# A change to a kernel

A Trainium2 kernel in Tile. Each change is traced through the code before it is run; then its result is given, and at the end why.

## The reference

~~~python
import numpy as np
import jax
import jax.numpy as jnp
def _softmax(x, axis=-1):
    return jax.nn.softmax(x, axis=axis)
def _gelu(x):
    return jax.nn.gelu(x, approximate=True)
def _silu(x):
    return jax.nn.silu(x)
def _sigmoid(x):
    return jax.nn.sigmoid(x)
def _layernorm(x, axis=-1, eps=1e-05):
    m = jnp.mean(x, axis=axis, keepdims=True)
    v = jnp.var(x, axis=axis, keepdims=True)
    return (x - m) / jnp.sqrt(v + eps)
def _scatter_add(tgt, idx, src, axis=0):
    return tgt.at[idx].add(src)
def _segment_sum(src, seg, n):
    return jax.ops.segment_sum(src, seg, n)
kernel_name = 'mk_sandwich_d1_jaxref_r8_67650f'
def setup_inputs(seed: int=0):
    np.random.seed(seed)
    _w = jnp.asarray
    def _L0_attn_setup():
        import jax, jax.numpy as jnp
        import numpy as np
        B, T, C = (4, 512, 256)
        key = jax.random.key(seed)
        k0, k1, k2, k3 = jax.random.split(key, 4)
        s = 0.02
        x = jax.random.normal(k0, (B, T, C), jnp.float32)
        W_act = jax.random.normal(k1, (C, 2 * C), jnp.float32) * s
        W_val = jax.random.normal(k2, (C, C), jnp.float32) * s
        W_rec = jax.random.normal(k3, (C, 2 * C), jnp.float32) * s
        return {'x': x, 'W_act': W_act, 'W_val': W_val, 'W_rec': W_rec}
    _L0_attn_in = _L0_attn_setup()
    def _L0_ffn_setup():
        import jax, jax.numpy as jnp
        import numpy as np
        B, S, H = (2, 64, 256)
        E, I, K = (64, 176, 6)
        NS = 2
        SH_I = I * NS
        key = jax.random.key(seed)
        ks = jax.random.split(key, 6)
        s = 0.02
        return {'hidden_states': jax.random.normal(ks[0], (B, S, H), jnp.float32), 'gate_w': jax.random.normal(ks[1], (E, H), jnp.float32) * s, 'experts_w1': jax.random.normal(ks[2], (E, I, H), jnp.float32) * s, 'experts_w2': jax.random.normal(ks[3], (E, H, I), jnp.float32) * s, 'shared_gate_up': jax.random.normal(ks[4], (2 * SH_I, H), jnp.float32) * s, 'shared_down': jax.random.normal(ks[5], (H, SH_I), jnp.float32) * s}
    _L0_ffn_in = _L0_ffn_setup()
    _d = {'L0_attn_x': _L0_attn_in['x'], 'L0_attn_W_act': _L0_attn_in['W_act'], 'L0_attn_W_val': _L0_attn_in['W_val'], 'L0_attn_W_rec': _L0_attn_in['W_rec'], 'L0_ffn_gate_w': _L0_ffn_in['gate_w'], 'L0_ffn_experts_w1': _L0_ffn_in['experts_w1'], 'L0_ffn_experts_w2': _L0_ffn_in['experts_w2'], 'L0_ffn_shared_gate_up': _L0_ffn_in['shared_gate_up'], 'L0_ffn_shared_down': _L0_ffn_in['shared_down']}
    _x0 = _d['L0_attn_x']
    _d['L0_attn_x'] = jax.random.normal(jax.random.fold_in(jax.random.key(seed), 1), (2, 512, 256), dtype=_x0.dtype)
    del _x0
    return _d
def reference(L0_attn_x, L0_attn_W_act, L0_attn_W_val, L0_attn_W_rec, L0_ffn_gate_w, L0_ffn_experts_w1, L0_ffn_experts_w2, L0_ffn_shared_gate_up, L0_ffn_shared_down):
    def _L0_attn_ref(x, W_act, W_val, W_rec):
        import jax, jax.numpy as jnp
        import numpy as np
        B, T, C = (4, 512, 256)
        Bx, Tx, Cx = x.shape
        shifted = jnp.concatenate([jnp.zeros_like(x[:, :1]), x[:, :-1]], axis=1)
        ct = jnp.concatenate([shifted, x], axis=-1)
        xv = jax.nn.sigmoid(jax.nn.relu(jnp.einsum('btk,ck->btc', ct, W_act)))
        z = xv.reshape(Bx, Tx, Cx // 2, 2)
        re, im = (z[..., 0], z[..., 1])
        mag = jnp.sqrt(re * re + im * im)
        m = jax.lax.cummax(mag, axis=1)
        re, im = (re / m, im / m)
        def cmul(a, b):
            ar, ai = a
            br, bi = b
            return (ar * br - ai * bi, ar * bi + ai * br)
        re_p, im_p = jax.lax.associative_scan(cmul, (re, im), axis=1)
        kv = jnp.stack([re_p, im_p], axis=-1).reshape(Bx, Tx, Cx)
        r = jax.nn.sigmoid(jax.nn.relu(jnp.einsum('btk,ck->btc', ct, W_rec)))
        return jnp.einsum('btk,ck->btc', kv, W_val) * r ** 4
    def _L0_ffn_ref(hidden_states, gate_w, experts_w1, experts_w2, shared_gate_up, shared_down):
        import jax, jax.numpy as jnp
        import numpy as np
        B, S, H = (2, 64, 256)
        E, I, K = (64, 176, 6)
        NS = 2
        SH_I = I * NS
        orig_shape = hidden_states.shape
        x = hidden_states.reshape(-1, orig_shape[-1])
        router_logits = x @ gate_w.T
        probs = jax.nn.softmax(router_logits, axis=-1)
        topk_w, topk_idx = jax.lax.top_k(probs, K)
        topk_w = topk_w / jnp.sum(topk_w, axis=-1, keepdims=True)
        combine = jnp.sum(jax.nn.one_hot(topk_idx, E, dtype=x.dtype) * topk_w[..., None], axis=1)
        h = jax.nn.silu(jnp.einsum('th,eih->tei', x, experts_w1))
        y = jnp.einsum('tei,ehi->teh', h, experts_w2)
        routed_out = jnp.einsum('teh,te->th', y, combine)
        gu = x @ shared_gate_up.T
        g, u = jnp.split(gu, 2, axis=-1)
        shared_out = jax.nn.silu(g) * u @ shared_down.T
        return (routed_out + shared_out).reshape(orig_shape)
    x = L0_attn_x
    x = x + _layernorm(_L0_attn_ref(_layernorm(x, axis=-1), L0_attn_W_act, L0_attn_W_val, L0_attn_W_rec), axis=-1)
    x = x + _layernorm(_L0_ffn_ref(_layernorm(x, axis=-1), L0_ffn_gate_w, L0_ffn_experts_w1, L0_ffn_experts_w2, L0_ffn_shared_gate_up, L0_ffn_shared_down), axis=-1)
    return x
_drawn_inputs = setup_inputs
def setup_inputs(seed=0):
    import zlib
    import numpy as np
    out = dict(_drawn_inputs(seed))
    spreads = {}
    factors = {}
    for name, (base, spread) in spreads.items():
        noise = np.random.default_rng([zlib.crc32(name.encode()), seed]).standard_normal(out[name].shape)
        drawn = base * np.exp(spread * noise) if base else spread * noise
        out[name] = jnp.asarray(drawn.astype(out[name].dtype))
    for name, factor in factors.items():
        out[name] = (out[name] * factor).astype(out[name].dtype)
    return out
~~~

## The kernel

This version passes the check below.

~~~python
from contextlib import ExitStack
from itertools import cycle
import concourse.bass as bass
import concourse.tile as tile
from concourse import mybir
from concourse.bass import ts
from concourse.masks import make_identity
from concourse._compat import with_exitstack
F32 = mybir.dt.float32
BF16 = mybir.dt.bfloat16
I32 = mybir.dt.int32
U32 = mybir.dt.uint32
AF = mybir.ActivationFunctionType
ALU = mybir.AluOpType
AX = mybir.AxisListType
P = 128
B, T, C = 2, 512, 256
NT = B * T
NTT = NT // P
TPB = T // P
KC = C // P
E, I, TOPK = 64, 176, 6
IB = I - P
SH = 352
EPS = 1e-5
SH_CHUNKS = [(0, 128), (128, 128), (256, 96)]
CAP = NT
NOV = NT * TOPK // P
FLOAT = 1
G = 2
NG = E // G
DEST = C + E
ROW = DEST + E
WROW = 2 * I + C
HALF = P // 2
SEL = 131072.0
MAGIC = 12582912.0
NEG = -3.0e38
GONE = -3.3e38
FAR = 1048576.0
ORDERED = {mybir.EngineType.PE, mybir.EngineType.DVE, mybir.EngineType.Activation, mybir.EngineType.SP}
SYNC = mybir.DependencyInfo(mybir.DependencyClass.Sync, mybir.DependencyReason.DATA)
@with_exitstack
def block_kernel(ctx: ExitStack, tc, x, w_act, w_rec, w_val, gate, wa, wb, wb_one, sh_gu, sh_dn, out):
    nc = tc.nc
    const = ctx.enter_context(tc.tile_pool(name="const", bufs=1))
    data = ctx.enter_context(tc.tile_pool(name="data", bufs=1))
    stat = ctx.enter_context(tc.tile_pool(name="stat", bufs=4))
    FIRST, SECOND = 11, 8
    PAIR = G * WROW + C
    wpool = ctx.enter_context(tc.tile_pool(name="wpool", bufs=FIRST))
    arena = data.tile([P, SECOND * PAIR], F32, name="arena")
    carved = 0
    def carve(*shape):
        nonlocal carved
        size = 1
        for d in shape:
            size *= d
        assert carved + size <= SECOND * PAIR
        names = [f"d{i}" for i in range(len(shape))]
        t = arena[:, carved : carved + size].rearrange(
            f"p ({' '.join(names)}) -> p {' '.join(names)}", **dict(zip(names, shape))
        )
        carved += size
        return t
    dram = ctx.enter_context(tc.tile_pool(name="dram", bufs=1, space=bass.MemoryType.DRAM))
    ps = ctx.enter_context(tc.tile_pool(name="ps", bufs=6, space=bass.MemoryType.PSUM))
    mix_stack = ExitStack()
    work = mix_stack.enter_context(tc.tile_pool(name="work", bufs=2))
    mix = mix_stack.enter_context(tc.tile_pool(name="mix", bufs=1))
    x_sb = data.tile([P, NTT, C], F32, name="x_sb")
    w_act_sb = carve(4, C)
    w_rec_sb = carve(4, C)
    r4 = carve(NTT, C)
    for i in range(0, NTT, 2):
        nc.sync.dma_start(
            x_sb[:, i : i + 2, :],
            x[i // TPB, (i % TPB) * P : (i % TPB + 2) * P].rearrange("(i p) c -> p i c", p=P),
        )
        if i == 0:
            nc.sync.dma_start(w_act_sb, w_act.rearrange("(k p) c -> p k c", p=P))
    nc.sync.dma_start(w_rec_sb, w_rec.rearrange("(k p) c -> p k c", p=P))
    xnT = mix.tile([P, KC, B, T + 1], F32, name="xnT")
    w_val_sb = const.tile([P, 2, C], F32, name="w_val_sb")
    nc.sync.dma_start(w_val_sb, w_val.rearrange("r p c -> p r c"))
    gate_sb = const.tile([P, KC, E], F32, name="gate_sb")
    nc.sync.dma_start(gate_sb, gate.rearrange("(k p) e -> p k e", p=P))
    sh_gu_sb = const.tile([P, KC, 2 * SH], F32, name="sh_gu_sb")
    nc.sync.dma_start(sh_gu_sb, sh_gu.rearrange("(k p) j -> p k j", p=P))
    sh_dn_sb = carve(len(SH_CHUNKS), C)
    for j, (o, n) in enumerate(SH_CHUNKS):
        nc.sync.dma_start(sh_dn_sb[:n, j, :], sh_dn[o : o + n, :])
    weights = {}
    def load_weights(g):
        n = g % (FIRST + SECOND)
        if n < FIRST:
            w = wpool.tile([P, PAIR], F32, tag="w", name="w_sb")
        else:
            w = arena[:, (n - FIRST) * PAIR : (n - FIRST + 1) * PAIR]
        wa_sb = w[:, : G * WROW].rearrange("p (g r) -> p g r", g=G)
        nc.sync.dma_start(wa_sb, wa[g * G : (g + 1) * G].rearrange("g p r -> p g r"))
        wb_sb = w[:HALF + IB, G * WROW :]
        nc.sync.dma_start(wb_sb, wb[g])
        weights[g] = (wa_sb, wb_sb)
    ident = const.tile([P, P], F32, name="ident")
    make_identity(nc, ident)
    eps_sb = const.tile([P, 1], F32, name="eps_sb")
    nc.gpsimd.memset(eps_sb, EPS)
    upper = const.tile([P, P], BF16, name="upper")
    nc.gpsimd.memset(upper, 1.0)
    nc.gpsimd.affine_select(
        out=upper, in_=upper, compare_op=ALU.is_ge, fill=0.0, base=0, pattern=[[1, P]],
        channel_multiplier=-1,
    )
    ones = const.tile([P, P], BF16, name="ones")
    nc.gpsimd.memset(ones, 1.0)
    big = const.tile([P, P], BF16, name="big")
    nc.gpsimd.memset(big, 0.0)
    nc.gpsimd.affine_select(
        out=big, in_=big, compare_op=ALU.not_equal, fill=SEL, base=0, pattern=[[-1, P]],
        channel_multiplier=1,
    )
    iota_i = carve(P).bitcast(I32)
    nc.gpsimd.iota(iota_i, pattern=[[1, P]], base=0, channel_multiplier=0)
    iota_f = const.tile([P, P], F32, name="iota_f")
    nc.gpsimd.tensor_copy(iota_f, iota_i)
    part_i = const.tile([P, 1], I32, name="part_i")
    nc.gpsimd.iota(part_i, pattern=[[0, 1]], base=0, channel_multiplier=1)
    part_f = const.tile([P, 1], F32, name="part_f")
    nc.gpsimd.tensor_copy(part_f, part_i)
    where = const.tile([P, NTT, 2], BF16, name="where")
    nc.gpsimd.tensor_scalar(where[:, :, 0], iota_f[:, :NTT], 1.0, None, ALU.add)
    nc.gpsimd.tensor_copy(where[:, :, 1], part_f.to_broadcast([P, NTT]))
    ecap = const.tile([P, E], BF16, name="ecap")
    nc.gpsimd.memset(ecap, 0.0)
    nc.gpsimd.tensor_scalar(ecap[0:1, :], iota_f[0:1, :E], float(CAP), None, ALU.mult)
    blank = const.tile([P, ROW], F32, name="blank")
    nc.gpsimd.memset(blank[:, :DEST], 0.0)
    nc.gpsimd.iota(blank[:, DEST:].bitcast(I32), pattern=[[0, E]], base=int(FAR), channel_multiplier=0)
    xs_d = dram.tile([E * CAP, ROW], F32, name="xs_d")
    xs_v = xs_d.rearrange("(e r) c -> r e c", e=E)
    for e in range(0, E, 16):
        nc.sync.dma_start(xs_v[:P, e : e + 16, :], blank.unsqueeze(1).to_broadcast([P, 16, ROW]))
    tok_d = dram.tile([NT, ROW], F32, name="tok_d")
    tok_v = tok_d.rearrange("(i p) c -> p i c", p=P)
    for g in range(FIRST):
        load_weights(g)
    first_i = const.tile([P, NTT], I32, name="first_i")
    for i in range(NTT):
        nc.gpsimd.iota(
            first_i[:, i : i + 1],
            pattern=[[0, 1]],
            base=TOPK * i * P - 1,
            channel_multiplier=TOPK,
        )
    first_f = const.tile([P, NTT], F32, name="first_f")
    nc.gpsimd.tensor_copy(first_f, first_i)
    y_d = dram.tile([NT * TOPK, C], F32, name="y_d")
    y_sh = data.tile([P, NTT, C], F32, name="y_sh")
    order = ExitStack()
    order.enter_context(tc.manual_schedule(engines=ORDERED))
    def inverse_root(var, n, tag):
        r = stat.tile([P, n], F32, tag=tag, name=tag)
        nc.scalar.activation(r, var, AF.Ln, bias=eps_sb)
        nc.scalar.activation(r, r, AF.Exp, scale=-0.5)
        return r
    def logs():
        nc.scalar.preload_act_table_set("natural_log_exp_and_others")
    def measured(src, mv):
        st = stat.tile([P, 6], F32, tag="st", name="st")
        nc.vector.bn_stats(st, src)
        nc.vector.bn_aggr(mv, st)
    H = T // 2
    NPC = NT // H
    TPC = H // P
    nc.gpsimd.memset(xnT[:, :, :, 0:1], 0.0)
    zs = [mix.tile([P, 2, H + 1], F32, name=f"z{c}") for c in range(NPC)]
    mv1s, xns = {}, {}
    def norm_measure(c):
        mv = mv1s[c] = stat.tile([P, TPC, 2], F32, tag="mv", name="mv")
        for j in range(TPC):
            measured(x_sb[:, c * TPC + j, :], mv[:, j, :])
    def norm_apply(c):
        mv = mv1s.pop(c)
        rstd = inverse_root(mv[:, :, 1], TPC, "rstd2")
        xn = xns[c] = work.tile([P, TPC, C], F32, tag="xn", name="xn", bufs=NPC)
        for j in range(TPC):
            nc.vector.tensor_scalar(
                xn[:, j, :], x_sb[:, c * TPC + j, :], mv[:, j, 0:1], rstd[:, j : j + 1],
                ALU.subtract, ALU.mult,
            )
    def to_channels(c):
        b, u = divmod(c, 2)
        xn = xns.pop(c)
        pt = ps.tile([P, KC, H], F32, tag="ps", name="pt")
        for k in range(KC):
            for i in range(TPC):
                nc.tensor.transpose(pt[:, k, ts(i, P)], xn[:, i, ts(k, P)], ident)
        nc.scalar.copy(xnT[:, :, b, 1 + u * H : 1 + (u + 1) * H], pt)
    sqs, cms, rms = {}, {}, {}
    def project_z(c):
        b, u = divmod(c, 2)
        pz = ps.tile([P, 2, H], F32, tag="ps", name="pz")
        for ri in range(2):
            for kk in range(4):
                o = u * H + kk // KC
                nc.tensor.matmul(
                    pz[:, ri, :],
                    w_act_sb[:, kk, ts(ri, P)],
                    xnT[:, kk % KC, b, o : o + H],
                    start=(kk == 0),
                    stop=(kk == 3),
                )
        nc.scalar.activation(zs[c][:, :, 1 : 1 + H], pz, AF.Sigmoid)
        sq = sqs[c] = mix.tile([P, 2, H], F32, tag="sq", name="sq", bufs=3)
        nc.scalar.activation(sq, zs[c][:, :, 1 : 1 + H], AF.Square)
    prs = {}
    def project_r(c):
        b, u = divmod(c, 2)
        pr = prs[c] = ps.tile([P, TPC, C], F32, tag="pr", name="pr", bufs=1)
        for j in range(TPC):
            for kk in range(4):
                o = u * H + j * P + kk // KC
                nc.tensor.matmul(
                    pr[:, j, :],
                    xnT[:, kk % KC, b, o : o + P],
                    w_rec_sb[:, kk, :],
                    start=(kk == 0),
                    stop=(kk == 3),
                )
    def gate_sigmoid(c):
        pr = prs.pop(c)
        rr = r4[:, c * TPC : (c + 1) * TPC, :]
        nc.scalar.activation(rr, pr, AF.Sigmoid)
        nc.scalar.activation(rr, rr, AF.Square)
        nc.scalar.activation(rr, rr, AF.Square)
    def gate_logs(c):
        pr = prs.pop(c)
        rr = r4[:, c * TPC : (c + 1) * TPC, :]
        nc.scalar.activation(rr, pr, AF.Relu)
        yield
        nc.scalar.activation(rr, rr, AF.Exp, scale=-1.0)
        yield
        nc.scalar.activation(rr, rr, AF.Ln, bias=1.0)
        yield
        nc.scalar.activation(rr, rr, AF.Exp, scale=-4.0)
        yield
    class Turns:
        def __init__(self):
            self.clock, self.streams, self.last = 0.0, [], None
        def add(self, gen, ready=0.0, place=None):
            place = len(self.streams) if place is None else place
            self.streams.insert(place, [gen, self.clock + ready, None])
        def run(self):
            while self.streams:
                free = [s for s in self.streams if s[2] is None or s[2]()]
                ready = [s for s in free if s[1] <= self.clock]
                if not ready:
                    self.clock = min(s[1] for s in free)
                    continue
                s = next((r for r in ready if r is not self.last), ready[0])
                s[2] = None
                said = next(s[0], None)
                if said is None:
                    self.streams.remove(s)
                elif callable(said):
                    s[2] = said
                elif isinstance(said, tuple):
                    s[1] = self.clock + said[1]
                else:
                    self.clock += said + (0.03 if s is self.last else -0.08)
                    self.last = s
    turns = Turns()
    def spent(n):
        return 0.16 + n / 960
    def largest(c):
        sq = sqs[c]
        nc.vector.tensor_scalar(sq[:, 1, :], sq[:, 1, :], 0.25, None, ALU.max)
        yield spent(H / 2)
        nc.vector.scalar_tensor_tensor(sq[:, 0, :], sq[:, 0, :], 0.25, sq[:, 1, :], ALU.max, ALU.add)
        yield spent(H)
        cm = cms[c] = mix.tile([P, H], F32, tag="cm", name="cm", bufs=3)
        nc.vector.tensor_tensor_scan(
            cm, sq[:, 0, :], sq[:, 0, :], cms[c - 1][:, H - 1 :] if c % 2 else 0.0, ALU.max, ALU.max
        )
        yield spent(2 * H)
    def roots(c):
        sq, cm = sqs[c], cms[c]
        rm = rms[c] = mix.tile([P, H], F32, tag="rm", name="rm", bufs=2)
        nc.scalar.activation(sq[:, 1, :], cm, AF.Ln)
        nc.scalar.activation(rm, sq[:, 1, :], AF.Exp, scale=-0.5)
        nc.scalar.activation(sq[:, 1, :], rm, AF.Square)
    def divide(c):
        sq, cm, rm = sqs.pop(c), cms[c], rms.pop(c)
        nc.vector.scalar_tensor_tensor(sq[:, 0, :], sq[:, 1, :], -0.5, cm, ALU.mult, ALU.mult)
        yield spent(H)
        nc.vector.scalar_tensor_tensor(rm, sq[:, 0, :], 1.5, rm, ALU.add, ALU.mult)
        yield spent(H)
        zc = zs[c][:, :, 1 : 1 + H]
        nc.vector.scalar_tensor_tensor(
            zc, zc, 0.5, rm.unsqueeze(1).to_broadcast([P, 2, H]), ALU.max, ALU.mult
        )
        yield spent(2 * H)
    def times(dst, low):
        shape = list(dst.shape)
        m = mix.tile([P, 2 * H], F32, tag="m", name="m", bufs=2)
        size = 1
        for d in shape[2:]:
            size *= d
        halves = []
        for u in range(2):
            h = m[:, u * H : u * H + 2 * size]
            if len(shape) == 3:
                h = h.rearrange("p (r n) -> p r n", r=2)
            else:
                h = h.rearrange("p (r n h) -> p r n h", r=2, n=shape[2])
            nc.vector.tensor_mul(h, dst, low[:, u : u + 1].to_broadcast(shape))
            halves.append(h)
        yield 2 * spent(2 * size) - 0.08
        nc.vector.tensor_sub(dst[:, 0], halves[0][:, 0], halves[1][:, 1])
        nc.vector.tensor_add(dst[:, 1], halves[0][:, 1], halves[1][:, 0])
        yield 2 * spent(size) - 0.08
    LEVELS = 3
    W = 1 << LEVELS
    def product(c):
        zc = zs[c]
        for k in range(LEVELS):
            h = 1 << k
            v = zc[:, :, 1 : 1 + H].rearrange("p r (n w) -> p r n w", w=2 * h)
            yield from times(v[:, :, :, 2 * h - 1], v[:, :, :, h - 1])
        if c % 2:
            yield from times(zc[:, :, W : W + 1], zc[:, :, 0:1])
        ends = zc[:, :, 1 : 1 + H].rearrange("p r (n w) -> p r n w", w=W)[:, :, :, W - 1]
        for k in range(H.bit_length() - 1 - LEVELS):
            h = 1 << k
            v = ends.rearrange("p r (n w h) -> p r n w h", w=2, h=h)
            yield from times(v[:, :, :, 1, :], v[:, :, :, 0, h - 1 : h])
        if not c % 2:
            nc.scalar.copy(zs[c + 1][:, :, 0:1], zc[:, :, H : H + 1])
        for k in reversed(range(LEVELS)):
            h = 1 << k
            o = 0 if c % 2 else 2 * h
            yield from times(zc[:, :, o + h : 1 + H : 2 * h], zc[:, :, o : 1 + H - h : 2 * h])
    def chain(*parts):
        for part in parts:
            yield from part
    def in_one_go(steps):
        for _ in steps:
            pass
    x2T = mix.tile([P, KC, NT], F32, name="x2T")
    hsh = carve(len(SH_CHUNKS), NT)
    tok = carve(NTT, ROW)
    sel = data.tile([P, NTT, E], BF16, name="sel")
    lg = data.tile([P, NTT, E + 10], F32, name="lg")
    nc.gpsimd.memset(lg[:, :, E : E + 2], NEG)
    none_sel = const.tile([P, E], BF16, name="none_sel")
    nc.gpsimd.memset(none_sel, 0.0)
    rank = data.tile([P, NTT, E], F32, name="rank")
    slot_i = data.tile([P, NTT, TOPK], I32, name="slot_i")
    shift = data.tile([P, NTT], F32, name="shift")
    cnt = ps.tile([P, E], F32, tag="cnt", name="cnt", bufs=1)
    scatters = []
    def values(t):
        c, j = divmod(t, TPC)
        pv = ps.tile([P, C], F32, tag="ps", name="pv")
        for ri in range(2):
            nc.tensor.matmul(
                pv, zs[c][:, ri, 1 + j * P : 1 + (j + 1) * P], w_val_sb[:, ri, :],
                start=(ri == 0), stop=(ri == 1),
            )
        return pv
    aside = {}
    passed = set()
    def behind(t, step):
        passed.add((t, step))
        for f in aside.pop((t, step), ()):
            f()
    def token_tile(t, pv):
        xt = x_sb[:, t, :]
        y = work.tile([P, C], F32, tag="y", name="y", bufs=4)
        nc.vector.scalar_tensor_tensor(y, r4[:, t, :], 0.0625, pv, ALU.max, ALU.mult)
        yield spent(C)
        mv = stat.tile([P, 2], F32, tag="mv_y", name="mv_y")
        st = stat.tile([P, 6], F32, tag="st", name="st")
        nc.vector.bn_stats(st, y)
        yield spent(C)
        nc.vector.bn_aggr(mv, st)
        rstd = inverse_root(mv[:, 1:2], 1, "rstd_y")
        behind(t, "A")
        yield spent(0)
        yield "wait", 0.9
        nc.vector.scalar_tensor_tensor(xt, y, rstd, xt, ALU.mult, ALU.add)
        yield spent(C)
        mv2 = stat.tile([P, 2], F32, tag="mv_x", name="mv_x")
        st = stat.tile([P, 6], F32, tag="st", name="st")
        nc.vector.bn_stats(st, xt)
        yield spent(C)
        nc.vector.bn_aggr(mv2, st)
        rstd2 = inverse_root(mv2[:, 1:2], 1, "rstd_x")
        behind(t, "B")
        yield spent(0)
        nc.vector.scalar_tensor_tensor(
            shift[:, t : t + 1], mv[:, 0:1], -1.0, rstd, ALU.mult, ALU.mult
        )
        yield spent(0)
        yield "wait", 0.7
        off = stat.tile([P, 1], F32, tag="off_x", name="off_x")
        nc.vector.scalar_tensor_tensor(off, mv2[:, 0:1], -1.0, rstd2, ALU.mult, ALU.mult)
        nc.scalar.activation(tok[:, t, :C], xt, AF.Identity, bias=off, scale=rstd2)
        pt = ps.tile([P, KC, P], F32, tag="ps", name="pt")
        for k in range(KC):
            nc.tensor.transpose(pt[:, k, :], tok[:, t, ts(k, P)], ident)
        yield spent(0)
        yield "wait", 1.2
        nc.scalar.copy(x2T[:, :, ts(t, P)], pt)
        pl = ps.tile([P, E], F32, tag="ps", name="pl")
        for k in range(KC):
            nc.tensor.matmul(
                pl, x2T[:, k, ts(t, P)], gate_sb[:, k, :], start=(k == 0), stop=(k == KC - 1)
            )
        behind(t, "P")
        yield "wait", 0.9
        lt = lg[:, t, :]
        nc.scalar.copy(lt[:, :E], pl)
        behind(t, "Q")
        yield "wait", 0.5
        yield lambda: t == 0 or (t - 1, "D") in passed
        nc.vector.max(lt[:, E + 2 :], lt[:, :E])
        yield spent(E)
        low = stat.tile([P, 1], F32, tag="low", name="low")
        nc.scalar.activation(low, lt[:, E + 2 : E + 3], AF.Copy, scale=-1.0)
        ex = work.tile([P, TOPK], F32, tag="ex", name="ex", bufs=2)
        tsum = stat.tile([P, 1], F32, tag="tsum", name="tsum")
        nc.scalar.activation(ex, lt[:, E + 2 : E + 8], AF.Exp, bias=low, accum_out=tsum)
        comb = tok[:, t, C:DEST]
        nc.scalar.activation(comb, lt[:, :E], AF.Exp, bias=low)
        nc.vector.memset(lt[:, E + 8 :], NEG)
        yield spent(0)
        rest = work.tile([P, E + 2], F32, tag="rest", name="rest", bufs=2)
        nc.vector.match_replace(rest, lt[:, E + 2 :], lt[:, : E + 2], GONE)
        yield spent(2 * E)
        nc.vector.tensor_scalar(sel[:, t, :], rest[:, :E], (NEG + GONE) / 2, None, ALU.is_lt)
        code = ps.tile([P, E], F32, tag="ps", name="code")
        nc.tensor.matmul(code, ones, ecap, start=True, stop=False)
        for j in range(t):
            nc.tensor.matmul(code, ones, sel[:, j, :], start=False, stop=False)
        nc.tensor.matmul(code, upper, sel[:, t, :], start=False, stop=False)
        nc.tensor.matmul(code, big, sel[:, t, :], start=False, stop=True)
        nc.tensor.matmul(cnt, ones, sel[:, t, :], start=(t == 0), stop=(t == NTT - 1))
        behind(t, "D")
        yield spent(E / 2)
        nc.vector.tensor_tensor_scan(
            tok[:, t, DEST:].bitcast(I32), sel[:, t, :], none_sel, first_f[:, t : t + 1], ALU.add, ALU.add
        )
        yield spent(2 * E)
        nc.vector.reciprocal(tsum, tsum)
        nc.scalar.activation(comb, comb, AF.Copy, scale=tsum)
        yield spent(0)
        yield "wait", 0.3
        slot = stat.tile([P, 8], F32, tag="slot", name="slot", bufs=2)
        nc.vector.max(slot, code)
        yield spent(E)
        nc.vector.tensor_scalar(slot_i[:, t, :], slot[:, :TOPK], -(SEL + 1.0), None, ALU.add)
        nc.scalar.copy(rank[:, t, :], code)
        for k in range(TOPK):
            ins = nc.gpsimd.indirect_dma_start(
                out=xs_d[:, :],
                out_offset=bass.IndirectOffsetOnAxis(ap=slot_i[:, t, k : k + 1].bitcast(U32), axis=0),
                in_=tok[:, t, :],
                in_offset=None,
            ).ins
            tc.declare_no_dep(ins, group="scatters", reason="slots are distinct")
            tc.add_to_no_dep_group("scatters", ins)
            scatters.append(ins)
        behind(t, "Z")
        yield spent(0)
    ups = mix.tile([P, len(SH_CHUNKS), NT - H], F32, name="ups")
    pgus = {}
    def shared_up(c, j):
        o, n = SH_CHUNKS[j]
        pgu = pgus[c, j] = ps.tile([P, 2, H], F32, tag="ps", name="pgu")
        for u, off in enumerate((o, SH + o)):
            for k in range(KC):
                nc.tensor.matmul(
                    pgu[:n, u, :],
                    sh_gu_sb[:, k, off : off + n],
                    x2T[:, k, ts(c, H)],
                    start=(k == 0),
                    stop=(k == KC - 1),
                )
    def shared_keep(c, j):
        n, pgu = SH_CHUNKS[j][1], pgus.pop((c, j))
        nc.scalar.copy(hsh[:n, j, ts(c, H)], pgu[:n, 0, :])
        nc.scalar.copy(ups[:n, j, ts(c, H)], pgu[:n, 1, :])
    def shared_last(j):
        c, n, pgu = NPC - 1, SH_CHUNKS[j][1], pgus.pop((NPC - 1, j))
        nc.scalar.activation(hsh[:n, j, ts(c, H)], pgu[:n, 0, :], AF.Silu)
        nc.vector.tensor_mul(hsh[:n, j, ts(c, H)], hsh[:n, j, ts(c, H)], pgu[:n, 1, :])
    def shared_silu():
        for j, (o, n) in enumerate(SH_CHUNKS):
            nc.scalar.activation(hsh[:n, j, : NT - H], hsh[:n, j, : NT - H], AF.Silu)
    def shared_mul():
        for j, (o, n) in enumerate(SH_CHUNKS):
            for c in range(NPC - 1):
                nc.vector.tensor_mul(hsh[:n, j, ts(c, H)], hsh[:n, j, ts(c, H)], ups[:n, j, ts(c, H)])
    def mixing():
        yield from product(0)
        for c in range(NPC):
            first, last = c * TPC, (c + 1) * TPC - 1
            if c:
                yield lambda c=c: (c * TPC - 1, "Z") in passed
            pvs = [values(first + j) for j in range(TPC)]
            if c + 1 < NPC:
                project_r(c + 1)
                gate = gate_logs(c + 1)
                step = lambda gate=gate: next(gate)
                aside[first, "Q"] = [step]
                aside[last, "Q"] = [step]
                aside[last, "D"] = [step, step]
            if c:
                for j in range(2):
                    shared_up(c - 1, j)
                aside[last, "P"] = [lambda c=c: shared_keep(c - 1, 0), lambda c=c: shared_up(c - 1, 2)]
                aside.setdefault((last, "Q"), []).append(lambda c=c: shared_keep(c - 1, 1))
                aside.setdefault((last, "Z"), []).append(lambda c=c: shared_keep(c - 1, 2))
            for j in range(TPC):
                turns.add(token_tile(first + j, pvs[j]), 1.3, place=j)
            if c + 1 < NPC:
                yield lambda: c + 1 in rms
                yield from divide(c + 1)
                if 0 < c + 2 < NPC:
                    yield lambda: c + 2 in cms
                    roots(c + 2)
                yield from product(c + 1)
    def maxima():
        for c, ready in ((1, 1.5), (2, 2.0), (3, 7.0)):
            yield "wait", ready
            yield from largest(c)
            if c == 1:
                roots(c)
    def shared_down(c):
        psh = ps.tile([P, TPC, C], F32, tag="ps", name="psh")
        for u in range(TPC):
            for j, (o, n) in enumerate(SH_CHUNKS):
                nc.tensor.matmul(
                    psh[:, u, :],
                    hsh[:n, j, ts(c * TPC + u, P)],
                    sh_dn_sb[:n, j, :],
                    start=(j == 0),
                    stop=(j == len(SH_CHUNKS) - 1),
                )
        nc.scalar.copy(y_sh[:, c * TPC : (c + 1) * TPC, :], psh)
    logs()
    norm_measure(0)
    norm_apply(0)
    to_channels(0)
    for c in (1, 2):
        norm_measure(c)
        norm_apply(c)
    project_z(0)
    norm_measure(3)
    to_channels(1)
    logs()
    in_one_go(largest(0))
    roots(0)
    in_one_go(divide(0))
    norm_apply(3)
    to_channels(2)
    for c in (1, 2):
        project_z(c)
    to_channels(3)
    project_r(0)
    gate_sigmoid(0)
    project_z(3)
    logs()
    def first_rows():
        nc.sync.dma_start(tok_v[:, :TPB, :], tok[:, :TPB, :])
    def more_weights():
        for g in (FIRST, FIRST + 1):
            load_weights(g)
    aside[TPB - 1, "Z"] = [first_rows]
    aside[(NPC - 1) * TPC - 1, "Z"] = [more_weights]
    turns.add(mixing())
    turns.add(maxima())
    turns.run()
    assert not aside
    nc.sync.dma_start(tok_v[:, TPB:, :], tok[:, TPB:, :])
    for j in range(len(SH_CHUNKS)):
        shared_up(NPC - 1, j)
    shared_silu()
    shared_mul()
    for j in range(len(SH_CHUNKS)):
        shared_last(j)
    for c in range(NPC):
        shared_down(c)
    mix_stack.close()
    moe = ctx.enter_context(tc.tile_pool(name="moe", bufs=1))
    hstack = ExitStack()
    hpool = hstack.enter_context(tc.tile_pool(name="hpool", bufs=2))
    cnt_sb = moe.tile([P, E], F32, name="cnt_sb")
    nc.vector.tensor_copy(cnt_sb, cnt)
    ext = moe.tile([P, E], F32, name="ext")
    nc.vector.tensor_scalar(ext, cnt_sb, 1.0, 1.0 / P, ALU.max, ALU.mult)
    nc.vector.tensor_scalar(ext, ext, -64.5 / P, MAGIC, ALU.add, ALU.add)
    nc.vector.tensor_scalar(ext, ext, -MAGIC, None, ALU.add)
    ovi = moe.tile([P, E], F32, name="ovi")
    nc.vector.tensor_tensor_scan(ovi, ext, ext, 0.0, ALU.add, ALU.max)
    base = moe.tile([P, E], F32, name="base")
    nc.vector.tensor_sub(base, ext, ovi)
    nc.vector.tensor_scalar(base, base, float(P), float(P), ALU.mult, ALU.add)
    total = moe.tile([P, 1], I32, name="total")
    nc.vector.tensor_scalar(total, ovi[:, E - 1 : E], -float(FLOAT), 0.0, ALU.add, ALU.max)
    ovr = moe.tile([P, E], F32, name="ovr")
    nc.vector.tensor_scalar(ovr, ovi, -float(FLOAT), None, ALU.add)
    off = moe.tile([P, E], F32, name="offr")
    nc.vector.tensor_scalar(off, base, float(FLOAT * P), None, ALU.add)
    def further(now, f):
        eid = stat.tile([P, 1], F32, tag="eid", name="eid")
        at = stat.tile([P, E], F32, tag="at", name="at")
        nc.vector.tensor_scalar(at, now, 0.0, None, ALU.is_le, ALU.add, accum_out=eid)
        nc.vector.tensor_scalar(eid, eid, float(E - 1), None, ALU.min)
        one = hpool.tile([P, E], F32, tag="one", name="one")
        nc.vector.tensor_scalar(one, iota_f[:, :E], eid, None, ALU.is_equal)
        ia = stat.tile([P, 1], I32, tag="ia", name="ia")
        nc.vector.scalar_tensor_tensor(ia, eid, float(P), part_f, ALU.mult, ALU.add)
        ib = stat.tile([P, 1], I32, tag="ib", name="ib")
        nc.vector.scalar_tensor_tensor(ib, eid, float(IB), part_f, ALU.mult, ALU.add)
        pick = hpool.tile([P, NTT, E], F32, tag="pick", name="pick", bufs=1)
        start = stat.tile([P, 1], F32, tag="start", name="start")
        nc.vector.tensor_mul(pick[:, 0, :], f, one)
        nc.vector.tensor_reduce(start, pick[:, 0, :], AX.X, ALU.add)
        nc.vector.scalar_tensor_tensor(start, eid, float(CAP), start, ALU.mult, ALU.add)
        nc.vector.tensor_mul(pick, rank, one.unsqueeze(1).to_broadcast([P, NTT, E]))
        at_slot = stat.tile([P, NTT], F32, tag="at_slot", name="at_slot")
        nc.vector.tensor_reduce(at_slot, pick, AX.X, ALU.add)
        nc.vector.tensor_scalar(at_slot, at_slot, start, -(SEL + 1.0), ALU.subtract, ALU.add)
        tab = ps.tile([P, 2], F32, tag="ps", name="tab")
        for i in range(NTT):
            place = hpool.tile([P, P], BF16, tag="place", name="place", bufs=NTT)
            nc.vector.tensor_scalar(place, iota_f, at_slot[:, i : i + 1], None, ALU.is_equal)
            nc.tensor.matmul(tab, place, where[:, i, :], start=(i == 0), stop=(i == NTT - 1))
        yield
        tab_sb = stat.tile([P, 2], F32, tag="tab_sb", name="tab_sb")
        nc.vector.tensor_copy(tab_sb, tab)
        row = stat.tile([P, 1], F32, tag="row", name="row")
        nc.vector.scalar_tensor_tensor(
            row, tab_sb[:, 0:1], float(P), tab_sb[:, 1:2], ALU.mult, ALU.add
        )
        none = stat.tile([P, 1], F32, tag="none", name="none")
        nc.vector.tensor_scalar(none, row, 1.0, FAR, ALU.is_lt, ALU.mult)
        src = stat.tile([P, 1], I32, tag="src", name="src")
        nc.vector.scalar_tensor_tensor(src, row, -float(P), none, ALU.add, ALU.add)
        wa_f = hpool.tile([P, WROW], F32, tag="wa_f", name="wa_f", bufs=1)
        nc.gpsimd.indirect_dma_start(
            out=wa_f,
            out_offset=None,
            in_=wa.rearrange("e p r -> (e p) r"),
            in_offset=bass.IndirectOffsetOnAxis(ap=ia.bitcast(U32), axis=0),
        )
        wb_f = hpool.tile([IB, C], F32, tag="wb_f", name="wb_f", bufs=1)
        nc.gpsimd.indirect_dma_start(
            out=wb_f,
            out_offset=None,
            in_=wb_one.rearrange("e p r -> (e p) r"),
            in_offset=bass.IndirectOffsetOnAxis(ap=ib[:IB].bitcast(U32), axis=0),
        )
        xg = hpool.tile([P, ROW], F32, tag="xg_f", name="xg_f", bufs=1)
        nc.gpsimd.tensor_copy(xg, blank)
        nc.gpsimd.indirect_dma_start(
            out=xg,
            out_offset=None,
            in_=tok_d[:, :],
            in_offset=bass.IndirectOffsetOnAxis(ap=src.bitcast(U32), axis=0),
            bounds_check=NT - 1,
            oob_is_err=False,
        )
        yield
        two = hpool.tile([P, E], F32, tag="two", name="two", bufs=1)
        nc.vector.tensor_mul(two, xg[:, C:DEST], one)
        wt = stat.tile([P, 1], F32, tag="wt", name="wt")
        nc.vector.tensor_reduce(wt, two, AX.X, ALU.add)
        nc.vector.tensor_mul(two, xg[:, DEST:].bitcast(I32), one)
        to = stat.tile([P, 1], F32, tag="to", name="to")
        nc.vector.tensor_reduce(to, two, AX.X, ALU.add)
        to_i = stat.tile([P, 1], I32, tag="to_i", name="to_i")
        nc.vector.tensor_copy(to_i, to)
        yield
        px = ps.tile([P, KC, P], F32, tag="ps", name="px")
        for k in range(KC):
            nc.tensor.transpose(px[:, k, :], xg[:, ts(k, P)], ident)
        xT = hpool.tile([P, KC, P], F32, tag="xT_f", name="xT_f", bufs=1)
        nc.vector.tensor_copy(xT, px)
        yield
        ph = ps.tile([P, I], F32, tag="ps", name="ph")
        for k in range(KC):
            nc.tensor.matmul(ph, xT[:, k, :], wa_f[:, ts(k, I)], start=(k == 0), stop=(k == KC - 1))
        h = hpool.tile([P, I], F32, tag="h_f", name="h_f", bufs=1)
        nc.scalar.activation(h, ph, AF.Silu)
        yield
        pt = ps.tile([P, 2, P], F32, tag="ps", name="pht")
        nc.tensor.transpose(pt[:, 0, :], h[:, :P], ident)
        nc.tensor.transpose(pt[:IB, 1, :], h[:, P:], ident)
        hT = hpool.tile([P, 2, P], F32, tag="hT_f", name="hT_f", bufs=1)
        nc.vector.tensor_copy(hT[:, 0, :], pt[:, 0, :])
        nc.vector.tensor_copy(hT[:IB, 1, :], pt[:IB, 1, :])
        yield
        py = ps.tile([P, C], F32, tag="ps", name="py")
        nc.tensor.matmul(py, hT[:, 0, :], wa_f[:, 2 * I :], start=True, stop=False)
        nc.tensor.matmul(py, hT[:IB, 1, :], wb_f, start=False, stop=True)
        y = hpool.tile([P, C], F32, tag="y_f", name="y_f", bufs=1)
        nc.scalar.activation(y, py, AF.Copy, scale=wt)
        collect(y, to_i)
        yield
    def after_scatters(ins):
        for w in scatters:
            tc.add_manual_dep(ins, w.name, SYNC, reason="reads what every scatter wrote")
    puts = []
    def collect(y, rows):
        ins = nc.gpsimd.indirect_dma_start(
            out=y_d[:, :],
            out_offset=bass.IndirectOffsetOnAxis(ap=rows.bitcast(U32), axis=0),
            in_=y,
            in_offset=None,
            bounds_check=TOPK * NT - 1,
            oob_is_err=False,
        ).ins
        tc.declare_no_dep(ins, group="puts", reason="rows of y_d are disjoint")
        tc.add_to_no_dep_group("puts", ins)
        puts.append(ins)
    def load(g):
        xg = hpool.tile([P, G, ROW], F32, tag="xg", name="xg", bufs=5)
        after_scatters(nc.sync.dma_start(xg, xs_v[:P, g * G : (g + 1) * G, :]).ins)
        return xg
    def turn(xg, g):
        px = ps.tile([P, G, KC, P], F32, tag="pr", name="px", bufs=1)
        for q in range(G):
            for k in range(KC):
                nc.tensor.transpose(px[:, q, k, :], xg[:, q, ts(k, P)], ident)
        cols = hpool.tile([P, 2, G], F32, tag="cols", name="cols", bufs=12)
        flat = xg.rearrange("p q r -> p (q r)")
        for u, o in enumerate((C + g * G, DEST + g * G)):
            nc.vector.tensor_copy(cols[:, u, :].bitcast(I32), flat[:, o : o + ROW + 2 : ROW + 1].bitcast(I32))
        xT = hpool.tile([P, G, KC, P], F32, tag="xT", name="xT")
        nc.vector.tensor_copy(xT, px)
        return xT, cols
    h_tiles = [hpool.tile([P, (G + 1) * P], F32, tag=f"h{i}", name="h", bufs=1) for i in range(2)]
    for t in h_tiles:
        nc.gpsimd.memset(t[:, G * P :], 0.0)
    h_turns = cycle(h_tiles)
    def up(xT, w1s):
        ph = ps.tile([P, G, I], F32, tag="ps", name="ph")
        for q, w1 in enumerate(w1s):
            for k in range(KC):
                nc.tensor.matmul(
                    ph[:, q, :], xT[:, q, k, :], w1[:, ts(k, I)], start=(k == 0), stop=(k == KC - 1)
                )
        h = next(h_turns)
        nc.scalar.activation(h[:, : G * P].rearrange("p (q c) -> p q c", q=G), ph[:, :, :P], AF.Silu)
        nc.scalar.activation(
            h[:, G * P :].rearrange("p (q c) -> p q c", q=G)[:, :, :IB], ph[:, :, P:], AF.Silu
        )
        return h
    def turn_h(h):
        pt = ps.tile([P, G + 1, P], F32, tag="ps", name="pht")
        for q in range(G):
            nc.tensor.transpose(pt[:, q, :], h[:, ts(q, P)], ident)
        nc.tensor.transpose(pt[: HALF + IB, G, :], h[:, G * P : G * P + HALF + IB], ident)
        hT = hpool.tile([P, G + 1, P], F32, tag="hT", name="hT")
        nc.vector.tensor_copy(hT[:, :G, :], pt[:, :G, :])
        nc.vector.tensor_copy(hT[: HALF + IB, G, :], pt[: HALF + IB, G, :])
        return hT
    def down(hT, w2as, w2b, wts, rows):
        pys = []
        for q in range(G):
            py = ps.tile([P, C], F32, tag="ps", name="py")
            nc.tensor.matmul(py, hT[:, q, :], w2as[q], start=True, stop=False)
            pys.append(py)
        for q in range(G):
            lo = q * HALF
            nc.tensor.matmul(pys[q], hT[lo : lo + IB, G, :], w2b[lo : lo + IB, :], start=False, stop=True)
        y = hpool.tile([P, G, C], F32, tag="y", name="y", bufs=6)
        for q in range(G):
            nc.scalar.activation(y[:, q, :], pys[q], AF.Copy, scale=wts[q])
            collect(y[:, q, :], rows[q])
    floats = []
    for f in range(FLOAT):
        now, at = ovi, base
        if f:
            now = moe.tile([P, E], F32, tag="now", name="now")
            nc.vector.tensor_scalar(now, ovi, -float(f), None, ALU.add)
            at = moe.tile([P, E], F32, tag="off", name="off")
            nc.vector.tensor_scalar(at, base, float(f * P), None, ALU.add)
        floats.append(further(now, at))
        next(floats[f])
    def float_step(n):
        f, step = divmod(n - 1, 6)
        if 0 <= f < FLOAT:
            next(floats[f])
    AHEAD = 4
    xgs, xTs, hs, hTs, cols = {}, {}, {}, {}, {}
    for g in range(AHEAD):
        xgs[g] = load(g)
    loaded = FIRST + SECOND
    for n in range(NG + 2):
        if n + AHEAD < NG:
            xgs[n + AHEAD] = load(n + AHEAD)
        if FIRST + 2 + n < FIRST + SECOND:
            load_weights(FIRST + 2 + n)
        if 0 <= n - 2 < NG:
            hTs[n - 2] = turn_h(hs.pop(n - 2))
        if n < NG:
            xTs[n], cols[n] = turn(xgs.pop(n), n)
        float_step(n)
        if 0 <= n - 1 < NG:
            wa_sb, wb_sb = weights[n - 1]
            hs[n - 1] = up(xTs.pop(n - 1), [wa_sb[:, q, : 2 * I] for q in range(G)])
        if 0 <= n - 2 < NG:
            m = n - 2
            wa_sb, wb_sb = weights[m]
            col = cols.pop(m)
            down(
                hTs.pop(m),
                [wa_sb[:, q, 2 * I :] for q in range(G)],
                wb_sb,
                [col[:, 0, q : q + 1] for q in range(G)],
                [col[:, 1, q : q + 1] for q in range(G)],
            )
            if m < NTT:
                nc.scalar.activation(x_sb[:, m, :], x_sb[:, m, :], AF.Identity, bias=shift[:, m : m + 1])
            if loaded < NG:
                load_weights(loaded)
                loaded += 1
    count = stat.tile([P, 1], I32, tag="count", name="count")
    nc.scalar.copy(count, total)
    left = nc.values_load(count[0:1, 0:1], min_val=0, max_val=NOV)
    with tc.For_i(0, left, 1):
        in_one_go(further(ovr, off))
        nc.vector.tensor_scalar(ovr, ovr, -1.0, None, ALU.add)
        nc.vector.tensor_scalar(off, off, float(P), None, ALU.add)
    hstack.close()
    tpool = ctx.enter_context(tc.tile_pool(name="tpool", bufs=3))
    y_v = y_d.rearrange("(i p k) c -> p i k c", k=TOPK, p=P)
    half = TOPK // 2
    yks, pos, mvs, rstds = {}, {}, {}, {}
    for i in range(NTT):
        yks[i] = tpool.tile([P, TOPK, C], F32, tag="yk", name="yk", bufs=NTT)
        for eng, o in ((nc.sync, 0), (nc.scalar, half)):
            ins = eng.dma_start(yks[i][:, o : o + half, :], y_v[:, i, o : o + half]).ins
            for w in puts:
                tc.add_manual_dep(ins, w.name, SYNC, reason="reads what every block wrote")
    def total_up(i):
        yk = yks.pop(i)
        po = pos[i] = ps.tile([P, C], F32, tag="ps", name="po")
        nc.tensor.matmul(po, ident, y_sh[:, i, :], start=True, stop=False)
        pieces = [(0, half)] if i < NTT - 2 else [(k, k + 1) for k in range(half)]
        for o, u in pieces:
            nc.vector.tensor_add(yk[:, o:u, :], yk[:, o:u, :], yk[:, half + o : half + u, :])
        for k in range(half):
            nc.tensor.matmul(po, ident, yk[:, k, :], start=False, stop=(k == half - 1))
    def measure(i):
        mv = mvs[i] = stat.tile([P, 2], F32, tag="mv_o", name="mv_o")
        st = stat.tile([P, 6], F32, tag="st", name="st")
        nc.vector.bn_stats(st, pos[i])
        nc.vector.bn_aggr(mv, st)
        rstd = rstds[i] = stat.tile([P, 1], F32, tag="rstd_o", name="rstd_o")
        nc.scalar.activation(rstd, mv[:, 1:2], AF.Sqrt, bias=eps_sb)
    def put_out(i):
        po, mv, rstd = pos.pop(i), mvs.pop(i), rstds.pop(i)
        nc.vector.reciprocal(rstd, rstd)
        o_sb = tpool.tile([P, C], F32, tag="o_sb", name="o_sb", bufs=4)
        if i < NTT - 2:
            shift = stat.tile([P, 1], F32, tag="shift", name="shift")
            nc.vector.scalar_tensor_tensor(shift, mv[:, 0:1], -1.0, rstd, ALU.mult, ALU.mult)
            nc.scalar.activation(o_sb, po, AF.Identity, bias=shift, scale=rstd)
            nc.gpsimd.tensor_add(o_sb, o_sb, x_sb[:, i, :])
        else:
            nc.vector.tensor_scalar(o_sb, po, mv[:, 0:1], rstd, ALU.subtract, ALU.mult)
            nc.vector.tensor_add(o_sb, o_sb, x_sb[:, i, :])
        b, t0 = i // TPB, (i % TPB) * P
        nc.sync.dma_start(out[b, t0 : t0 + P, :], o_sb)
    for i in range(NTT + 1):
        if i < NTT:
            total_up(i)
        if i >= 1:
            measure(i - 1)
        if i >= 2:
            put_out(i - 2)
    put_out(NTT - 1)
    order.close()
def kernel(**inputs):
    import numpy as np
    import concourse.bacc as bacc
    from concourse.bass_utils import run_bass_kernel_spmd
    a = {k: np.asarray(v) for k, v in inputs.items()}
    w1 = a["L0_ffn_experts_w1"].reshape(E, I, KC, P).transpose(0, 3, 2, 1).reshape(E, P, KC * I)
    w2 = a["L0_ffn_experts_w2"].transpose(0, 2, 1)
    wb = np.zeros((NG, G, P // G, C), np.float32)
    wb[:, :, :IB] = w2[:, P:].reshape(NG, G, IB, C)
    arrays = {
        "x": a["L0_attn_x"],
        "w_act": a["L0_attn_W_act"].reshape(P, 2, 2 * C).transpose(2, 1, 0).reshape(2 * C, C),
        "w_rec": a["L0_attn_W_rec"].T,
        "w_val": a["L0_attn_W_val"].reshape(C, P, 2).transpose(2, 1, 0),
        "gate": a["L0_ffn_gate_w"].T,
        "wa": np.concatenate([w1, w2[:, :P]], axis=2),
        "wb": wb.reshape(NG, P, C)[:, : HALF + IB],
        "wb_one": w2[:, P:],
        "sh_gu": a["L0_ffn_shared_gate_up"].T,
        "sh_dn": a["L0_ffn_shared_down"].T,
    }
    arrays = {f"in_{k}": np.ascontiguousarray(v) for k, v in arrays.items()}
    nc = bacc.Bacc("TRN2", target_bir_lowering=False, num_devices=1)
    args = [
        nc.dram_tensor(k, v.shape, mybir.dt.from_np(v.dtype), kind="ExternalInput").ap()
        for k, v in arrays.items()
    ]
    args.append(nc.dram_tensor("out", (B, T, C), F32, kind="ExternalOutput").ap())
    with tile.TileContext(nc) as tc:
        block_kernel(tc, *args)
    r = run_bass_kernel_spmd(nc, [arrays], core_ids=[0])
    return r.results[0]["out"]
~~~

## The check

Each version is built for the chip and then run in the instruction-level simulator with its race detector on. The run must end, and the outputs must be finite and agree with the reference within bounds. A version can fail by a data race, a semaphore race, a deadlock, NaN or inf, wrong values, a read of memory that it has not written, or a refusal by the build. The simulator fills memory that was never written with NaN and refuses most reads of bytes that still belong to an earlier tile. Tile gives a tile its slot at its first write; tiles of one tag take their slots in the order in which the code first writes them, while other ready work may be reordered; a deadlock over slots is found when the kernel is built.

## Change 1, to the kernel above

~~~diff
--- before.py
+++ after.py
@@ -38,6 +38,7 @@
 NEG = -3.0e38
 GONE = -3.3e38
 FAR = 1048576.0
+HUGE = 1.0e30
 ORDERED = {mybir.EngineType.PE, mybir.EngineType.DVE, mybir.EngineType.Activation, mybir.EngineType.SP}
 SYNC = mybir.DependencyInfo(mybir.DependencyClass.Sync, mybir.DependencyReason.DATA)
 @with_exitstack
@@ -140,7 +141,9 @@
     xs_d = dram.tile([E * CAP, ROW], F32, name="xs_d")
     xs_v = xs_d.rearrange("(e r) c -> r e c", e=E)
     for e in range(0, E, 16):
-        nc.sync.dma_start(xs_v[:P, e : e + 16, :], blank.unsqueeze(1).to_broadcast([P, 16, ROW]))
+        nc.sync.dma_start(
+            xs_v[:P, e : e + 16, DEST:], blank[:, DEST:].unsqueeze(1).to_broadcast([P, 16, E])
+        )
     tok_d = dram.tile([NT, ROW], F32, name="tok_d")
     tok_v = tok_d.rearrange("(i p) c -> p i c", p=P)
     for g in range(FIRST):
@@ -526,6 +529,8 @@
             for j in range(TPC):
                 turns.add(token_tile(first + j, pvs[j]), 1.3, place=j)
             if c + 1 < NPC:
+                if c == 0:
+                    yield "wait", 3.6
                 yield lambda: c + 1 in rms
                 yield from divide(c + 1)
                 if 0 < c + 2 < NPC:
@@ -731,6 +736,9 @@
         xg = hpool.tile([P, G, ROW], F32, tag="xg", name="xg", bufs=5)
         after_scatters(nc.sync.dma_start(xg, xs_v[:P, g * G : (g + 1) * G, :]).ins)
         return xg
+    def bound(xg):
+        for q in range(G):
+            nc.vector.tensor_scalar(xg[:, q, :C], xg[:, q, :C], -HUGE, HUGE, ALU.max, ALU.min)
     def turn(xg, g):
         px = ps.tile([P, G, KC, P], F32, tag="pr", name="px", bufs=1)
         for q in range(G):
@@ -793,7 +801,7 @@
         floats.append(further(now, at))
         next(floats[f])
     def float_step(n):
-        f, step = divmod(n - 1, 6)
+        f, step = divmod(n - 3, 6)
         if 0 <= f < FLOAT:
             next(floats[f])
     AHEAD = 4
@@ -809,7 +817,11 @@
         if 0 <= n - 2 < NG:
             hTs[n - 2] = turn_h(hs.pop(n - 2))
         if n < NG:
+            if n == 0:
+                bound(xgs[0])
             xTs[n], cols[n] = turn(xgs.pop(n), n)
+            if n + 1 < NG:
+                bound(xgs[n + 1])
         float_step(n)
         if 0 <= n - 1 < NG:
             wa_sb, wb_sb = weights[n - 1]
~~~

### Trace

1. Hunks in diff order.
- `HUGE = 1.0e30`: a new constant.
- The initial fill of `xs_d` writes only columns `DEST:` (320 to 383) of each expert's first 128 rows. `blank` itself is unchanged.
- `mixing()` gains `yield "wait", 3.6` at c = 0. It touches only the order in which the DVE, ACT and PE code is emitted.
- `bound(xg)`: two in-place DVE `tensor_scalar` operations on `xg[:, q, :C]`, tag `xg`, 5 bufs.
- `float_step` uses `n - 3`, so the PSUM tile `tab` and the stat tiles of `further` live longer.
- The main loop bounds tile 0 before its turn, and tile n+1 after turn n.

2. The fill. `xs_v[:P, e:e+16, DEST:]` has shape [128, 16, 64], and so does the broadcast of `blank[:, DEST:]`. The source may repeat, and each destination element is named once. The last dim is contiguous, 256 bytes. The outer dim is 128, so k = 16 and each engine gets 128 data descriptors, far below 65,535. Four trips, e = 0, 16, 32, 48, cover all 64 experts. The scatters later write whole rows of `xs_d`, which overlap the fill, so Tile orders them after it. `load` still gets explicit edges from every scatter.

3. Who writes columns 0 to 319 of an empty slot? With 1024 tokens times 6 choices, an expert has about 96 rows on average. Expert e with 96 tokens leaves rows 96 to 127 with only the destination column block written. `load` nevertheless reads all 384 columns through `xs_v[:P, g*G:(g+1)*G, :]`. In the simulator those 320 columns arrive in `xg` as NaN. This is a read of DRAM filled with NaN, not of another tile's bytes. The remaining question is where the NaN goes.

4. Destination of such a row. `DEST:` was filled by `iota` with base `int(FAR)` = 1048576. `cols[:, 1, q]` picks column `DEST + g*G + q` as int32. `collect` has `bounds_check=TOPK * NT - 1` = 6143 and `oob_is_err=False`, so the row is dropped. An empty slot writes nothing to `y_d`.

5. Can the row harm its neighbours before that? `nc.tensor.transpose(px[:, q, k, :], xg[:, q, ts(k, P)], ident)` takes all 128 token rows, so a NaN in one row enters `px`. `bound` stands in front: for n = 0, `bound(xgs[0])` comes before `turn(xgs.pop(0), 0)`; for n = 1, `xgs[1]` was bounded after turn 0; a middle tile 16 is bounded at n = 15; tile 31 is bounded at n = 30, since `n + 1 < NG` is 31 < 32. At n = 31 the guard stops the call. Every tile is bounded exactly once before its turn, and `xgs[n + 1]` always exists because loads run four ahead.

6. Does the clamp remove NaN? The op is max with -1e30, then min with 1e30. It does if the DVE max returns the number when its other operand is NaN. The Trainium skill does not say what max does with NaN. With number-preferring max, each such element becomes -1e30. With propagating max and min, the NaN stays and enters the transpose. The printed lines cannot close this; it is the main risk.

7. Magnitudes under the first reading. The transpose leaves other tokens' columns unchanged. For the empty row, `ph` is -1e30 times a sum of 256 weights of scale 0.02, around 3e29, and even 1e32 would be finite. Silu gives a large number or zero. The second transpose again leaves other rows unchanged. `py` stays far below 3e38. Token rows are PSUM partitions in `ph` and `py`, so values do not cross rows.

8. Columns C to DEST are not bounded. `cols[:, 0, q]` copies the weight through `.bitcast(I32)`, so an empty row has a NaN weight. `activation(y[:, q, :], pys[q], AF.Copy, scale=wts[q])` makes NaN in that row of `y` only. The scale is per partition and the row is dropped as in step 4. No matmul or reduction reads `cols` or `y`. It would matter only if an intermediate NaN is itself reported.

9. `further` is untouched by the missing fill. It reads `tok_d`, written in full by `first_rows` and the second store, and its out-of-range rows keep `blank`, whose `memset(blank[:, :DEST], 0.0)` remains. Its column reduction stays within a partition.

10. `float_step`. `further` yields once at creation and six more times; n = 3 to 8 supply steps 0 to 5, before the loop ends at 33. Now `tab` holds one of six `ps` slots until its DVE copy at n = 3. Writes of the tag after it: ph (n = 1), pht, ph, py, py (n = 2), then pht at n = 3, which comes before the copy of `tab` in DVE order. Would that seventh tile need `tab`'s slot? Only under strict rotation, and then PE would wait on DVE and DVE on PE. Tile allocates from a free pool, and ph of n = 1 is released by its two Silu reads, with no tie to `tab`. Five slots serve the four `ps` tiles of a trip, so no cycle forms.

11. `xg` slots. At trip n, tiles n to n+4 are live, which is five. `load(n+4)` needs tile n-1, whose last readers sit in `turn(n-1)`. `bound(xgs[n+1])` waits for a load issued three trips earlier, or before the loop. SP and DVE have no cycle. The clamp is SBUF to SBUF with exactly matching input and output, legal for DVE. Its write precedes the transposes through Tile's tracking.

12. The 3.6 wait. The generator's ready time moves and `run` advances the clock to the minimum, so it resumes. Then `c + 1 in rms` waits on `roots(1)` from `maxima`, which does not depend on `mixing`. Could `largest(3)` now precede `divide(1)`? It needs the `cm` slot of 0: `cm` of 0 was last read by `largest(1)` and `divide(0)`, both earlier. `sq` of 3 took the slot of 0. `rm` of 2 is written only after `divide(1)` and takes the slot of 0. `product` uses no `ps` tile, so PSUM order changes little. `aside` entries are set before the token tiles that fire them, so `assert not aside` holds.

13. Weighing. Build, ordering and slots close. The riskiest access is the read of unfilled columns of `xs_d`. It is made harmless by `bound` before each transpose and by `bounds_check` in `collect`, provided max drops NaN and an intermediate NaN in a discarded row is allowed. If either condition fails, NaN is the first symptom. A pass is somewhat more likely.

Verdict before the run: it passes the check (chance of passing: 62 in 100).

### Result

The version produced NaN or inf.

~~~text
NonfiniteError: xs_d_129 has 10240 nan elements, 10.416666666666668%
~~~

## Why change 1 failed

Another version passed the same check. Against the failing version (the hunks that bear on the fault; 5 others are left out):

~~~diff
--- before.py
+++ after.py
@@ -38,7 +38,6 @@
 NEG = -3.0e38
 GONE = -3.3e38
 FAR = 1048576.0
-HUGE = 1.0e30
 ORDERED = {mybir.EngineType.PE, mybir.EngineType.DVE, mybir.EngineType.Activation, mybir.EngineType.SP}
 SYNC = mybir.DependencyInfo(mybir.DependencyClass.Sync, mybir.DependencyReason.DATA)
 @with_exitstack
@@ -141,9 +137,10 @@
     xs_d = dram.tile([E * CAP, ROW], F32, name="xs_d")
     xs_v = xs_d.rearrange("(e r) c -> r e c", e=E)
     for e in range(0, E, 16):
-        nc.sync.dma_start(
-            xs_v[:P, e : e + 16, DEST:], blank[:, DEST:].unsqueeze(1).to_broadcast([P, 16, E])
-        )
+        nc.sync.dma_start(xs_v[:P, e : e + 16, :], blank.unsqueeze(1).to_broadcast([P, 16, ROW]))
+    nc.sync.dma_start(sh_gu_sb, sh_gu.rearrange("(k p) j -> p k j", p=P))
+    for j, (o, n) in enumerate(SH_CHUNKS):
+        nc.sync.dma_start(sh_dn_sb[:n, j, :], sh_dn[o : o + n, :])
     tok_d = dram.tile([NT, ROW], F32, name="tok_d")
     tok_v = tok_d.rearrange("(i p) c -> p i c", p=P)
     for g in range(FIRST):
@@ -736,9 +732,6 @@
         xg = hpool.tile([P, G, ROW], F32, tag="xg", name="xg", bufs=5)
         after_scatters(nc.sync.dma_start(xg, xs_v[:P, g * G : (g + 1) * G, :]).ins)
         return xg
-    def bound(xg):
-        for q in range(G):
-            nc.vector.tensor_scalar(xg[:, q, :C], xg[:, q, :C], -HUGE, HUGE, ALU.max, ALU.min)
     def turn(xg, g):
         px = ps.tile([P, G, KC, P], F32, tag="pr", name="px", bufs=1)
         for q in range(G):
@@ -817,11 +810,7 @@
         if 0 <= n - 2 < NG:
             hTs[n - 2] = turn_h(hs.pop(n - 2))
         if n < NG:
-            if n == 0:
-                bound(xgs[0])
             xTs[n], cols[n] = turn(xgs.pop(n), n)
-            if n + 1 < NG:
-                bound(xgs[n + 1])
         float_step(n)
         if 0 <= n - 1 < NG:
             wa_sb, wb_sb = weights[n - 1]
~~~

The changed fill writes only `xs_v[:P, e : e + 16, DEST:]`. Columns 0 to 319 of a row with no scattered token therefore keep the simulator's NaN.

`load` then copies all 384 columns through `nc.sync.dma_start(xg, xs_v[:P, g * G : (g + 1) * G, :])`. That view holds 128 × 2 × 384 = 98304 elements. The message's 10240 is 32 × 320, and 10240 / 98304 is its 10.4167 percent. So the refused access is one such load, with 32 empty rows over its two experts. It is likely `load(0)`, the first of these loads; the message does not name g.

The rule comes from the message: the data read from `xs_d` is tested for NaN. `bound` works on `xg`, after that read, so it cannot help.

The repair restores `blank.unsqueeze(1).to_broadcast([P, 16, ROW])` over the whole row and drops `bound` and `HUGE`. This cures it, because every column loaded now has a writer.

Whether a chip is harmed is unclear. `collect` drops an empty row by its index, and finite stale values are clamped. A stale NaN that passed the clamp would enter a transpose. Not run.

The trace in hindsight. Step 3 had the cause: "In the simulator those 320 columns arrive in `xg` as NaN." It then went on with "The remaining question is where the NaN goes" and assumed that only the destination of a NaN matters.

The check lists NaN or inf and a read of memory that the version has not written among the ways to fail, and memory never written holds NaN. With 6144 choices over 64 experts, an average of 96 rows against the 128 loaded makes empty rows certain somewhere. The `DEST:` slice and the full-row load were enough to forecast a failure by NaN.

Step 6 called the DVE's max "the main risk", but the run ended at a read of `xs_d`, before any clamp of that tile. Step 8 named the right condition, an intermediate NaN being reported, but for `cols` and `y` only, although the load meets it earlier. Step 13 made the pass depend on that condition and still leaned to a pass.

The NaN weights of step 8 do not arise in the passing version, because its fill writes those columns too.

To carry over. When a change narrows an initial fill of a DRAM buffer, compare the columns written with the columns that the first load reads in rows nothing else writes. A clamp after the load cannot satisfy a checker that tests the loaded data itself.
